# A change to a kernel

A Trainium2 kernel in raw Bass. Each change is traced through the code before it is run; then its result is given, and at the end why.

## The inputs

From the reference program:

~~~python
kernel_name = 'mk_perceiver_d1_seqx_r2_49ff15'
~~~

The reference program's inputs, by name, type and shape:

~~~text
x: float32 [1, 512, 512]
ctx_768: float32 [1, 8192, 384]
L0_xattn_Wq: float32 [512, 1024]
L0_xattn_Wk: float32 [384, 1024]
L0_xattn_Wv: float32 [384, 1024]
L0_xattn_Wo: float32 [1024, 512]
L0_xattn_bo: float32 [512]
L0_attn_Wq: float32 [512, 512]
L0_attn_Wk: float32 [512, 512]
L0_attn_Wv: float32 [512, 512]
L0_attn_Wo: float32 [512, 512]
L0_ffn_router_w: float32 [512, 8]
L0_ffn_w_in: float32 [8, 512, 512]
L0_ffn_b_in: float32 [8, 512]
L0_ffn_w_out: float32 [8, 512, 512]
L0_ffn_b_out: float32 [8, 512]
~~~

## The kernel

This version passes the check below. Parts that the changes do not touch are left out, as marked.

~~~python
import math
from contextlib import ExitStack
import concourse.bass as bass
import numpy as np
from concourse import mybir
F32 = mybir.dt.float32
F16 = mybir.dt.float16
ALU = mybir.AluOpType
ACT = mybir.ActivationFunctionType
X_AXIS = mybir.AxisListType.X
P = 128
D = 512
T = 512
QT = T // P
DT = D // P
EPS = 1e-5
NKEY = 8192
CTX = 384
CT = CTX // P
HX = 16
DH = 64
PAIRS = HX // 2
CHUNK = 2048
NCHUNK = NKEY // CHUNK
KB = CHUNK // P
DUOS = KB // 2
STEPS = 2 * DUOS
KT = CHUNK // 512
VW = 2 * DH + 1
CTX_SCALE = 16.0
W_SCALE = 256.0
KV_SCALE = 16.0
Q_SCALE = 16.0
P_SCALE = 256.0
M_UNIT = 64.0
KV_EVAC = KV_SCALE / (CTX_SCALE * W_SCALE)
EXP_SCALE = 1.0 / (Q_SCALE * KV_SCALE * math.sqrt(DH))
HS = 16
DS = D // HS
E = 8
# ... lines 41 to 70 stand in the diff
    for t in range(QT):
        i = nc.vector.bn_stats(stats[:, t, :], x[:, t, :])
    i.then_inc(ln_step, 1)
    dve.wait_ge(ln_step, 1)
    for t in range(QT):
        i = nc.vector.bn_aggr(mv[:, t, :], stats[:, t, :])
    i.then_inc(ln_step, 1)
    dve.wait_ge(ln_step, 2)
    nc.vector.tensor_scalar(rs[:, 0, :], mv[:, :, 1], EPS, None, ALU.add).then_inc(ln_step, 1)
    dve.wait_ge(root, 1)
    nc.vector.reciprocal(rs[:, 2, :], rs[:, 1, :]).then_inc(ln_step, 1)
    dve.wait_ge(ln_step, 4)
    nc.vector.tensor_tensor(rs[:, 3, :], rs[:, 2, :], rs[:, 2, :], ALU.mult).then_inc(ln_step, 1)
    dve.wait_ge(ln_step, 5)
    nc.vector.tensor_tensor(rs[:, 4, :], rs[:, 3, :], rs[:, 0, :], ALU.mult).then_inc(ln_step, 1)
    dve.wait_ge(ln_step, 6)
    nc.vector.tensor_scalar(rs[:, 5, :], rs[:, 4, :], -0.5, 1.5, ALU.mult, ALU.add).then_inc(ln_step, 1)
    dve.wait_ge(ln_step, 7)
    nc.vector.tensor_tensor(rs[:, 6, :], rs[:, 5, :], rs[:, 2, :], ALU.mult).then_inc(ln_step, 1)
    dve.wait_ge(ln_step, 8)
    for t in range(QT):
        i = nc.vector.tensor_scalar(xn[:, t, :], x[:, t, :], mv[:, t, 0:1], rs[:, 6, t:t + 1],
                                    ALU.subtract, ALU.mult)
# ... lines 94 to 96 left out
def prologue(nc, a, dram, keep):
    with ExitStack() as ctx:
        sb = lambda name, shape, dt=F32: ctx.enter_context(nc.sbuf_tensor(name, shape, dt))
        sem = lambda name: ctx.enter_context(nc.semaphore(name))
# ... lines 101 to 105 left out
        xnT = sb("xnT", [P, DT, T])
        wq = sb("wq", [P, DT, HX * DH])
        qout = sb("qout", [P, 2, T])
# ... lines 109 to 120 left out
        with nc.Block() as block:
            @block.sync
            def _(sp):
                sp.dma_start(x[:], a["x"][0].rearrange("(t p) d -> p t d", p=P)).then_inc(x_loaded, 16)
                sp.dma_start(wq[:], a["L0_xattn_Wq"].rearrange("(k p) n -> p k n", p=P)).then_inc(wq_loaded, 16)
                for n in range(NPIECE):
                    if n >= 2:
                        sp.wait_ge(ctx_lo, n - 1)
                    sp.dma_start(raw[:, n % 2], a["ctxT"].rearrange("(k p) n -> p k n", p=P)[
                        :, :, n * PIECE:(n + 1) * PIECE]).then_inc(raw_loaded[n % 2], 16)
            @block.gpsimd
            def _(pool):
# ... lines 133 to 135 left out
                for m in (keep.ident, keep.ident16):
                    nc.gpsimd.affine_select(out=m[:], in_=m[:], compare_op=ALU.not_equal, fill=1.0, base=0,
                                            pattern=[[-1, P]], channel_multiplier=1).then_inc(ident_set, 1)
            @block.scalar
            def _(act):
                act.wait_ge(ln_step, LN_VAR)
                nc.scalar.activation(rs[:, 1, :], rs[:, 0, :], ACT.Sqrt).then_inc(root, 1)
                for n in range(NPIECE):
                    act.wait_ge(raw_loaded[n % 2], 16 * (n // 2 + 1))
                    nc.scalar.activation(keep.ctx[:, 0, :, n * PIECE:(n + 1) * PIECE], raw[:, n % 2], ACT.Copy,
                                         scale=CTX_SCALE).then_inc(ctx_hi, 1)
                for n in range(PAIRS):
# ... lines 148 to 150 left out
                    nc.scalar.activation(qout[:, n % 2, :], ps[n % 4][:], ACT.Copy).then_inc(q_out, 1)
                    act.wait_ge(q_out, n + 1)
                    act.dma_start(dram.q[n], qout[:, n % 2, :]).then_inc(q_stored[n % 2], 16)
                for s in q_stored:
                    act.wait_ge(s, 16 * PAIRS // 2)
            @block.vector
            def _(dve):
# ... lines 158 to 162 left out
                for n in range(NPIECE):
                    dve.wait_ge(ctx_hi, n + 1)
                    nc.vector.scalar_tensor_tensor(
                        out=keep.ctx[:, 1, :, n * PIECE:(n + 1) * PIECE], in0=raw[:, n % 2], scalar=CTX_SCALE,
                        in1=keep.ctx[:, 0, :, n * PIECE:(n + 1) * PIECE], op0=ALU.mult,
                        op1=ALU.subtract).then_inc(ctx_lo, 1)
            @block.tensor
            def _(pe):
# ... lines 171 to 179 left out
                for n in range(PAIRS):
# ... lines 181 to 186 left out
def cross_attention(nc, a, dram, keep):
    with ExitStack() as ctx:
        sb = lambda name, shape, dt=F32: ctx.enter_context(nc.sbuf_tensor(name, shape, dt))
        sem = lambda name: ctx.enter_context(nc.semaphore(name))
        C = keep.ctx
        SA = sb("sa", [P, 2, 2, CHUNK], F16)
        SB = sb("sb", [P, 2, 2, CHUNK], F16)
        VT = sb("vt", [P, 2, KB, 2, VW], F16)
        QA = sb("qa", [P, 2, 2, T], F16)
        MB = sb("mb", [P, 2, 2, T], F16)
        w_raw = sb("w_raw", [P, 2, CT, P])
        w_hl = sb("w_hl", [P, 2, 2, CT, P], F16)
        q_raw = sb("q_raw", [P, T])
        p32 = sb("p32", [P, 2, 1024])
        ph = sb("ph", [P, RING, 1024], F16)
        pl = sb("pl", [P, RING, 1024], F16)
        acc = sb("acc", [P, 2, 2, 2, DH + 1])
        out = sb("out", [P, QT, 2, DH])
        rec = sb("rec", [P, 2, 2, 2])
        cmx = sb("cmx", [P, 2, QT, KT])
        cm = sb("cm", [P, 2, QT])
        m16 = sb("m16", [P, 2, 2, QT], F16)
        md = sb("md", [P, 2, QT])
        corr = sb("corr", [P, 2, 2, QT])
        ln_p = sb("ln_p", [P, 1])
        spair = [ctx.enter_context(nc.psum_tensor(f"scores{i}", [P, 2, 512], F32)) for i in range(2)]
        work = [ctx.enter_context(nc.psum_tensor(f"work{i}", [P, 512], F32)) for i in range(2)]
        O = ctx.enter_context(nc.psum_tensor("pv", [P, 2, 512], F32))
        O_view = O[:, :, 0:2 * VW].rearrange("p b (t n) -> p b t n", n=VW)
        scores_ready, exp_done, ph_ready = sem("scores_ready"), sem("exp_done"), sem("ph_ready")
        pl_ready, av_done, o_free = sem("pl_ready"), sem("av_done"), sem("o_free")
# ... lines 218 to 238 stand in the diff
                def load_w(p):
                    for n, w in enumerate(("wk_pairs", "wv_pairs")):
                        sp.dma_start(w_raw[:, n].rearrange("p k n -> p (k n)"),
                                     a[w][one_of(p)].rearrange("a p n -> (a p) n")).then_inc(w_loaded, 16)
                def load_q(p):
# ... lines 244 to 250 stand in the diff
                    sp.wait_ge(out_norm, p + 1)
                    sp.dma_start(dram.o[one_of(p)].rearrange("a p n -> (a p) n"),
                                 out[:].rearrange("p t h d -> p (t h d)")).then_inc(out_stored, 16)
                sp.sem_inc(out_stored, HEAD)
                load_w(0)
                load_q(0)
                with sp.Fori(0, PAIRS - 1) as p:
                    pair(p, False)
                pair(PAIRS - 1, True)
                sp.wait_ge(out_stored, 16 * PAIRS + HEAD)
            @block.gpsimd
            def _(pool):
                nc.gpsimd.memset(ln_p[:], math.log(P_SCALE)).then_inc(consts_set, 1)
                nc.gpsimd.memset(VT[:, :, :, :, DH:DH + 1], 1.0).then_inc(consts_set, 1)
                pool.wait_ge(consts_set, 2)
# ... lines 266 to 286 stand in the diff
                                                         w_hl[:, 1, w, k, :],
                                                         start=(k == 0 and (x, w) == (0, 0)),
# ... lines 289 to 296 stand in the diff
                        h = job[1]
                        pe.wait_ge(m_ready, 2 * item + h + 1)
                        for q in range(QT):
# ... lines 300 to 372 stand in the diff
                        for rows in (slice(0, DH), slice(DH, P)):
# ... lines 374 to 445 stand in the diff
                        rows = slice(h * DH, (h + 1) * DH)
# ... lines 447 to 455 stand in the diff
                        nc.vector.tensor_scalar(m16[:, par, h, :], cm[:, h, :], 1.0 / M_UNIT, None,
                                                ALU.mult).then_inc(m_ready, 1)
                        return
                    nc.vector.scalar_tensor_tensor(out=m16[:, par, h, :], in0=cm[:, h, :], scalar=1.0 / M_UNIT,
                                                   in1=m16[:, 1 - par, h, :], op0=ALU.mult,
                                                   op1=ALU.max).then_inc(m_ready, 1)
# ... lines 462 to 502 stand in the diff
                    if c == 0:
# ... lines 504 to 510 stand in the diff
                                scalar=corr[:, par, h, q:q + 1], in1=O_view[:, q // 2, q % 2, 0:DH + 1],
                                op0=ALU.mult, op1=ALU.add)
                    i.then_inc(o_part, 1)
                    dve.wait_ge(o_part, unit + 1)
                    for b in range(2):
# ... lines 516 to 561 stand in the diff
    angle = np.concatenate([angle, angle], axis=-1).T
    turn = np.zeros((P, P), np.float32)
    for n in range(P):
        d = n % DS
        if d < DS // 2:
            turn[n + DS // 2, n] = -1.0
        else:
            turn[n - DS // 2, n] = 1.0
    tile4 = lambda t: np.ascontiguousarray(np.tile(t, (P // DS, 1)).astype(np.float32))
    return tile4(np.cos(angle)), tile4(np.sin(angle)), turn
def self_attention(nc, a, dram, keep, x):
    with ExitStack() as ctx:
        sb = lambda name, shape, dt=F32: ctx.enter_context(nc.sbuf_tensor(name, shape, dt))
        sem = lambda name: ctx.enter_context(nc.semaphore(name))
        ident = keep.ident
        big = sb("big", [P, PAIRS, T])
        o_all = sb("o_all", [P, PAIRS, QT, P])
        wo_x = sb("wo_x", [P, PAIRS, D])
        bo = sb("bo", [P, D])
        xn = sb("xn_t", [P, QT, D])
        xT = sb("xT", [P, DT, T])
        w_at = {n: sb(f"w_{n}", [P, DT, D]) for n in ("Wq", "Wk", "Wv", "Wo")}
        cos, sin, turn, causal = sb("cos", [P, T]), sb("sin", [P, T]), sb("turn", [P, P]), sb("causal", [P, P])
        qk = sb("qk", [P, 2 * DT, T])
        v = sb("v", [P, QT, D])
        r0, r1, r2 = sb("r0", [P, T]), sb("r1", [P, T]), sb("r2", [P, T])
        pr = sb("pr", [P, 2, QT, T])
        pT = sb("pT", [P, 2, QT, T])
# ... lines 590 to 593 left out
        bank = [ctx.enter_context(nc.psum_tensor(f"bank{i}", [P, 512], F32)) for i in range(8)]
# ... lines 595 to 608 left out
        with nc.Block() as block:
            @block.sync
            def _(sp):
                for t in range(QT):
                    sp.dma_start(o_all[:, :, t, :], dram.o.rearrange("a p (t n) -> p a t n", t=QT)[:, :, t, :]
                                 ).then_inc(loaded["o"], 16)
                sp.dma_start(wo_x[:], a["L0_xattn_Wo"].rearrange("(k p) n -> p k n", p=P)).then_inc(loaded["wo_x"], 16)
                sp.dma_start(x[:], a["x"][0].rearrange("(t p) d -> p t d", p=P)).then_inc(loaded["x"], 16)
                sp.dma_start(bo[:], a["L0_xattn_bo"].rearrange("(o n) -> o n", o=1).broadcast_to([P, D])
                             ).then_inc(loaded["bo"], 16)
                for n in ("Wq", "Wk", "Wv", "Wo"):
                    sp.dma_start(w_at[n][:], a[f"attn_{n}T"].rearrange("(k p) n -> p k n", p=P)).then_inc(loaded[n], 16)
                for t, n in ((cos, "rope_cos"), (sin, "rope_sin"), (turn, "rope_turn"), (causal, "causal")):
                    sp.dma_start(t[:], a[n]).then_inc(loaded["rope"], 16)
            @block.tensor
            def _(pe):
                pe.wait_ge(loaded["o"], 16 * QT)
                for n in range(PAIRS):
                    if n >= 4:
                        pe.wait_ge(o_turned_out, n - 3)
                    for t in range(QT):
                        i = nc.tensor.transpose(bank[n % 4][:, t * P:(t + 1) * P], o_all[:, n, t, :], ident[:])
                    i.then_inc(o_turned, 1)
                pe.wait_ge(loaded["wo_x"], 16)
                pe.wait_ge(o_turned_out, PAIRS)
                for t in range(QT):
                    for k in range(PAIRS):
                        i = nc.tensor.matmul(bank[4 + t][:], oT[:, k, t * P:(t + 1) * P], wo_x[:, k, :],
                                             start=(k == 0), stop=(k == PAIRS - 1))
                    i.then_inc(y_ready, 1)
                pe.wait_ge(ln_step, LN_DONE)
                for d in range(DT):
                    for t in range(QT):
                        i = nc.tensor.transpose(bank[d][:, t * P:(t + 1) * P], xn[:, t, d * P:(d + 1) * P], ident[:])
                    i.then_inc(x_turned, 1)
                pe.wait_ge(x_turned_out, DT)
                for n in range(2 * DT):
# ... lines 646 to 651 left out
                    for k in range(DT):
                        i = nc.tensor.matmul(bank[4 + n % 4][:], w_at[name][:, k, m * P:(m + 1) * P], xT[:, k, :],
# ... lines 654 to 709 left out
            def _(act):
                act.wait_ge(ln_step, LN_VAR)
                nc.scalar.activation(rs[:, 1, :], rs[:, 0, :], ACT.Sqrt).then_inc(root, 1)
                for n in range(2 * DT):
                    act.wait_ge(proj, n + 1)
                    nc.scalar.activation(qk[:, n, :], bank[4 + n % 4][:], ACT.Copy).then_inc(proj_out, 1)
                for t in range(QT):
                    act.wait_ge(v_ready, t + 1)
                    nc.scalar.activation(v[:, t, :], bank[4 + t][:], ACT.Copy).then_inc(v_out, 1)
# ... lines 719 to 729 left out
                for n in range(HS):
# ... lines 731 to 737 left out
                    if n % 4 == 3:
                        act.wait_ge(av_ready, n // 4 + 1)
                        nc.scalar.activation(oT[:, n // 4, :], bank[6 + n // 4 % 2][:], ACT.Copy).then_inc(av_out, 1)
            @block.vector
            def _(dve):
                for n in range(PAIRS):
                    dve.wait_ge(o_turned, n + 1)
                    nc.vector.tensor_copy(oT[:, n, :], bank[n % 4][:]).then_inc(o_turned_out, 1)
# ... lines 746 to 751 left out
                for t in range(QT):
                    dve.wait_ge(y_ready, t + 1)
                    nc.vector.tensor_tensor(x[:, t, :], x[:, t, :], bank[4 + t][:], ALU.add).then_inc(x1_ready, 1)
                dve.wait_ge(x1_ready, 1 + QT)
                layer_norm_rows(nc, dve, x, xn, stats, mv, rs, ln_step, root)
                for d in range(DT):
                    dve.wait_ge(x_turned, d + 1)
                    nc.vector.tensor_copy(xT[:, d, :], bank[d][:]).then_inc(x_turned_out, 1)
                for n in range(2 * DT):
# ... lines 761 to 763 left out
                    nc.vector.tensor_tensor(r0[:], bank[n % 4][:], sin[:], ALU.mult).then_inc(rope_step, 1)
                    nc.vector.tensor_tensor(r1[:], qk[:, n, :], cos[:], ALU.mult).then_inc(rope_step, 1)
                    dve.wait_ge(rope_step, 2 * n + 2)
                    nc.vector.tensor_tensor(qk[:, n, :], r0[:], r1[:], ALU.add).then_inc(rope_done, 1)
                def soft(n):
# ... lines 769 to 780 left out
                    nc.vector.tensor_scalar(nb[:, n, :], mx[:, n, :], -1.0 / math.sqrt(DS), None,
                                            ALU.mult).then_inc(s_bias, 1)
# ... lines 783 to 795 left out
                for t in range(QT):
                    dve.wait_ge(z_ready, t + 1)
                    nc.vector.tensor_tensor(x[:, t, :], x[:, t, :], bank[t][:], ALU.add).then_inc(x2_ready, 1)
                dve.wait_ge(x2_ready, QT)
def experts(nc, a, keep, out, x):
    with ExitStack() as ctx:
        sb = lambda name, shape, dt=F32: ctx.enter_context(nc.sbuf_tensor(name, shape, dt))
        sem = lambda name: ctx.enter_context(nc.semaphore(name))
# ... lines 804 to 829 left out
        with nc.Block() as block:
            @block.sync
            def _(sp):
                def load(e, b, wait):
                    if wait:
                        sp.wait_ge(up_ready, HT * (e - 1))
                    sp.dma_start(w_in[:, b], a["L0_ffn_w_in"][one_of(e)].rearrange("e (k p) n -> p (e k) n", p=P)
                                 ).then_inc(in_loaded[b], 16)
                    if wait:
                        sp.wait_ge(down_ready, QT * (e - 1))
                    sp.dma_start(w_out[:, b], a["L0_ffn_w_out"][one_of(e)].rearrange("e (k p) n -> p (e k) n", p=P)
                                 ).then_inc(out_loaded[b], 16)
                for t, s in ((router, a["L0_ffn_router_w"].rearrange("(k p) n -> p k n", p=P)),
                             (b_in, a["b_in_columns"]), (b_out, a["L0_ffn_b_out"])):
                    sp.dma_start(t[:], s).then_inc(small_loaded, 16)
# ... lines 845 to 849 left out
                sp.wait_ge(down_out, QT * (E + 1))
                sp.dma_start(out[0].rearrange("(t p) d -> p t d", p=P), x[:]).then_inc(stored, 16)
                sp.wait_ge(stored, 16)
            @block.tensor
            def _(pe):
# ... lines 855 to 907 left out
            def _(act):
# ... lines 909 to 930 left out
            def _(dve):
# ... lines 932 to 941 left out
                nc.vector.tensor_scalar(lneg[:], lmax[:], -1.0, None, ALU.mult).then_inc(lg_step, 1)
# ... lines 943 to 959 left out
                nc.vector.tensor_tensor(gate[:], probs[:], left[:], ALU.subtract).then_inc(gates_ready, 1)
# ... lines 961 to 965 left out
                def add(e, column):
                    for t in range(QT):
                        dve.wait_ge(down_ready, QT * e + t + 1)
                        dve.wait_ge(down_out, QT * e + t + 1)
                        nc.vector.scalar_tensor_tensor(out=x[:, t, :], in0=down[t][:], scalar=gate[:, t, column],
                                                       in1=x[:, t, :], op0=ALU.mult, op1=ALU.add).then_inc(down_out, 1)
# ... lines 972 to 975 left out
def build(nc, a, out):
# ... lines 977 to 979 left out
    with ExitStack() as ctx:
        keep.ident = ctx.enter_context(nc.sbuf_tensor("ident", [P, P], F32))
        keep.ident16 = ctx.enter_context(nc.sbuf_tensor("ident16", [P, P], F16))
        with nc.sbuf_tensor("ctx_halves", [P, 2, CT, NKEY], F16) as keep.ctx:
# ... lines 984 to 1013 left out
~~~

## The check

Each version is built for the chip and then run in the instruction-level simulator with its race detector on. The run must end, and the outputs must be finite and agree with the reference within bounds. A version can fail by a data race, a semaphore race, a deadlock, NaN or inf, wrong values, a read of memory that it has not written, or a refusal by the build. The simulator fills memory that was never written with NaN and refuses most reads of bytes that still belong to an earlier tile.

## Change 1, to the kernel above

~~~diff
--- before.py
+++ after.py
@@ -41,30 +41,41 @@
 H = 512
 RING = 4
 HEAD = 4
+PSTEPS = NCHUNK * STEPS
+KV_KEYS = 256
+KV_JOBS = CHUNK // KV_KEYS
+LAG = 2
 def job_plan():
-    maxes = [[("M", h, q, k) for q in range(QT) for k in range(KT)] for h in range(2)]
-    a, b = maxes
-    steps = [[("K", k)] for k in range(KT)]
-    for v, n in zip(range(KT), (2, 2, 2, 1)):
-        steps.append([("V", v)] + [a.pop(0) for _ in range(n)])
-        if v < KT - 1:
-            steps.append([a.pop(0) for _ in range(3)])
-    steps[-1] += [b.pop(0)]
-    steps.append([b.pop(0) for _ in range(3)])
-    steps.append([("R", 0)] + [b.pop(0) for _ in range(2)])
-    steps += [[b.pop(0) for _ in range(3)] for _ in range(2)]
-    steps.append([b.pop(0) for _ in range(4)])
-    assert not a and not b and len(steps) == STEPS
+    steps = [[] for _ in range(STEPS)]
+    for t in range(KT):
+        for n in range(2):
+            steps[4 * t + n].append((("K", 2 * t + n), False))
+            steps[4 * t + 2 + n].append((("V", 2 * t + n), False))
+        at = [4 * t + 2, 4 * t + 2, 4 * t + 3, 4 * t + 3] if t < KT - 1 else [4 * t + 2] * 4
+        for q in range(QT):
+            steps[at[q]].append((("M", 0, q, t), False))
+        for q in range(QT):
+            s = 4 * t + 4 + q // 2
+            steps[s % STEPS].append((("M", 1, q, t), s >= STEPS))
+    steps[STEPS - 1].append((("R", 0), False))
+    steps[2].append((("R", 1), True))
+    for s in steps:
+        s.sort(key=lambda j: not j[1])
+        kv = [j for j in s if j[0][0] in "KV"]
+        rest = [j for j in s if j[0][0] not in "KV"]
+        s[:] = rest[:1] + kv + rest[1:]
     return steps
 PLAN = job_plan()
-JOBS = sum(map(len, PLAN)) + 1
-JOB_AT = {}
-for _step in PLAN:
-    for _job in _step:
-        JOB_AT[_job] = len(JOB_AT)
-JOB_AT[("R", 1)] = JOBS - 1
+JOBS = sum(map(len, PLAN))
+EARLY = [job for step in PLAN for job, late in step if not late]
+LATE = JOBS - len(EARLY)
+NUMBER = {job: n for n, (job, late) in enumerate(j for step in PLAN for j in step)}
+FIRST_NUMBER = {job: LATE + n for n, job in enumerate(EARLY)}
+LAST_NUMBER = {job: n for n, job in enumerate(j for step in PLAN for j, late in step if late)}
+KV_ORDER = {job: n for n, job in enumerate(j for j in EARLY if j[0] in "KV")}
 LAST_MAX = [("M", h, QT - 1, KT - 1) for h in range(2)]
-W_SPLIT_STEP = 12
+WK_STEP = STEPS - 2
+assert JOBS % 2 == 0
 def one_of(n):
     return slice(n, n + 1) if isinstance(n, int) else bass.ds(n, 1)
 def layer_norm_rows(nc, dve, x, xn, stats, mv, rs, ln_step, root):
@@ -218,21 +229,37 @@
         job_filled, job_free, out_stored = sem("job_filled"), sem("job_free"), sem("out_stored")
         hi_ready, corr_ready = sem("hi_ready"), sem("corr_ready")
         cm_ready, m_ready, md_ready = sem("cm_ready"), sem("m_ready"), sem("md_ready")
-        w_loaded, w_hi, w_split = sem("w_loaded"), sem("w_hi"), sem("w_split")
+        w_loaded, w_hi, w_split = sem("w_loaded"), [sem("wk_hi"), sem("wv_hi")], [sem("wk_split"), sem("wv_split")]
         q_loaded, q_hi, q_set = sem("q_loaded"), sem("q_hi"), sem("q_set")
         o_part, out_rec, out_norm = sem("o_part"), sem("out_rec"), sem("out_norm")
         consts_set = sem("consts_set")
         def after(n):
             return n + 1 + HEAD
-        def k_rows(h):
-            return (slice(0, DH), slice(DH, P)) if h == 0 else (slice(DH, P), slice(0, DH))
-        def chunk_steps(p, last):
-            for c in range(NCHUNK):
-                for d in range(STEPS):
-                    none = last and c == NCHUNK - 1
-                    yield c, d, p * NCHUNK + c, None if none else (c + 1) % NCHUNK
-        def corr_count(item_pair, c, h):
-            return (item_pair * (NCHUNK - 1) + c - 1) * 2 + h + 1
+        def early(item, job):
+            return item * JOBS + NUMBER[job]
+        def where(p, s, last):
+            c, d = divmod(s % PSTEPS, STEPS)
+            pair = p + s // PSTEPS
+            return pair, c, d, pair * NCHUNK + c, None if last and c == NCHUNK - 1 else (c + 1) % NCHUNK
+        def corr_count(pair, c, h):
+            return (pair * (NCHUNK - 1) + c - 1) * 2 + h + 1
+        def jobs_of(p, s, last):
+            pair, c, d, item, nxt = where(p, s, last)
+            number = NUMBER if nxt is not None else LAST_NUMBER
+            for job, late in PLAN[d]:
+                if late or nxt is not None:
+                    n = number[job]
+                    of = (pair, item, c) if late else (pair + 1 if nxt == 0 else pair, item + 1, nxt)
+                    yield ((item + 1) * JOBS + n, n % 2, job) + of
+        def run_pairs(eng, step, finish):
+            for s in range(LAG):
+                step(0, s, False)
+            with eng.Fori(0, PAIRS - 1) as p:
+                for s in range(LAG, PSTEPS + LAG):
+                    step(p, s, False)
+            for s in range(LAG, PSTEPS):
+                step(PAIRS - 1, s, True)
+            finish()
         with nc.Block() as block:
             @block.sync
             def _(sp):
@@ -244,7 +271,8 @@
                     sp.dma_start(q_raw[:], dram.q[one_of(p)].rearrange("a p n -> (a p) n")).then_inc(q_loaded, 16)
                 def pair(p, last):
                     if not last:
-                        sp.wait_ge(w_split, p + 1)
+                        for s in w_split:
+                            sp.wait_ge(s, p + 1)
                         load_w(p + 1)
                         sp.wait_ge(q_set, 2 * p + 2)
                         load_q(p + 1)
@@ -266,21 +294,19 @@
                 nc.gpsimd.memset(SB[DH:DH + 1], M_UNIT).then_inc(consts_set, 1)
             @block.tensor
             def _(pe):
-                def job(item, c, job):
-                    n = JOB_AT[job]
-                    W = work[n % 2]
-                    par = c % 2
-                    pe.wait_ge(job_free, after(item * JOBS + n - 2))
+                def fill(n, bank, job, item, c, k_done):
+                    W, par = work[bank], c % 2
+                    pe.wait_ge(job_free, after(n - 2))
                     if job[0] == "K":
-                        keys = slice(c * CHUNK + job[1] * 512, c * CHUNK + (job[1] + 1) * 512)
+                        keys = slice(c * CHUNK + job[1] * KV_KEYS, c * CHUNK + (job[1] + 1) * KV_KEYS)
                         for k in range(CT):
                             for w, x in [(0, 0), (0, 1), (1, 0)]:
-                                i = nc.tensor.matmul(W[:], w_hl[:, 0, w, k, :], C[:, x, k, keys],
+                                i = nc.tensor.matmul(W[:, 0:KV_KEYS], w_hl[:, 0, w, k, :], C[:, x, k, keys],
                                                      start=(k == 0 and (w, x) == (0, 0)),
                                                      stop=(k == CT - 1 and (w, x) == (1, 0)))
                     elif job[0] == "V":
-                        for b in range(4):
-                            k0 = c * CHUNK + (job[1] * 4 + b) * P
+                        for b in range(KV_KEYS // P):
+                            k0 = c * CHUNK + job[1] * KV_KEYS + b * P
                             for k in range(CT):
                                 for x, w in [(0, 0), (0, 1), (1, 0)]:
                                     i = nc.tensor.matmul(W[:, b * P:(b + 1) * P], C[:, x, k, k0:k0 + P],
@@ -289,8 +315,8 @@
                                                          stop=(k == CT - 1 and (x, w) == (1, 0)))
                     elif job[0] == "M":
                         _, h, q, kt = job
-                        if (q, kt) == (0, 0):
-                            pe.wait_ge(job_free, after(item * JOBS + JOB_AT[("K", KT - 1)]))
+                        if h == 0:
+                            pe.wait_ge(job_free, after(k_done(("K", 2 * kt + 1))))
                         i = nc.tensor.matmul(W[:], QA[:, par, h, q * P:(q + 1) * P],
                                              SA[:, par, h, kt * 512:(kt + 1) * 512], start=True, stop=True)
                     else:
@@ -300,73 +326,87 @@
                             i = nc.tensor.matmul(W[0:1, q * P:(q + 1) * P], m16[:, par, h, q:q + 1],
                                                  keep.ident16[:], start=True, stop=True)
                     i.then_inc(job_filled, 1)
-                def scores(item, c, d):
+                def scores(item, c, d, b, nxt):
                     g = item * STEPS + d
                     h, par = d // DUOS, c % 2
-                    if d % DUOS == 0:
-                        pe.wait_ge(job_free, after(item * JOBS + JOB_AT[("R", h)]))
-                    pe.wait_ge(exp_done, after(g - 2))
-                    for b in range(2):
-                        kb = (d % DUOS) * 2 + b
-                        nc.tensor.matmul(spair[d % 2][:, b, :], SA[:, par, h, kb * P:(kb + 1) * P],
-                                         QA[:, par, h, :], start=True, stop=False)
-                        i = nc.tensor.matmul(spair[d % 2][:, b, :], SB[0:DH + 1, par, h, kb * P:(kb + 1) * P],
-                                             MB[0:DH + 1, par, h, :], start=False, stop=True)
-                    i.then_inc(scores_ready, 1)
-                def weigh(item, c, d):
+                    if b == 0:
+                        if d == 0:
+                            pe.wait_ge(job_free, after(early(item, ("R", 0))))
+                        if d == DUOS:
+                            late = NUMBER if nxt is not None else LAST_NUMBER
+                            pe.wait_ge(job_free, after((item + 1) * JOBS + late[("R", 1)]))
+                        pe.wait_ge(exp_done, after(g - 2))
+                    kb = (d % DUOS) * 2 + b
+                    nc.tensor.matmul(spair[d % 2][:, b, :], SA[:, par, h, kb * P:(kb + 1) * P],
+                                     QA[:, par, h, :], start=True, stop=False)
+                    i = nc.tensor.matmul(spair[d % 2][:, b, :], SB[0:DH + 1, par, h, kb * P:(kb + 1) * P],
+                                         MB[0:DH + 1, par, h, :], start=False, stop=True)
+                    if b == 1:
+                        i.then_inc(scores_ready, 1)
+                def weigh(item, c, d, b):
                     g = item * STEPS + d
                     h, par, at = d // DUOS, c % 2, d % RING
-                    if d % DUOS == 0:
-                        pe.wait_ge(o_free, after(2 * item + h - 1))
-                    pe.wait_ge(pl_ready, after(g))
-                    for b in range(2):
-                        kb = (d % DUOS) * 2 + b
-                        for q in range(QT):
-                            o = (q % 2) * VW
-                            cols = slice(b * T + q * P, b * T + (q + 1) * P)
-                            nc.tensor.matmul(O[:, q // 2, o:o + VW], ph[:, at, cols], VT[:, par, kb, h, :],
-                                             start=(kb == 0 and q % 2 == 0), stop=False, skip_group_check=True)
-                            i = nc.tensor.matmul(O[:, q // 2, o:o + DH + 1], pl[:, at, cols],
-                                                 VT[:, par, kb, h, 0:DH + 1], start=False,
-                                                 stop=(kb == KB - 1), skip_group_check=True)
-                    i.then_inc(av_done, 1)
-                def pair(p, last):
-                    for c, d, item, nxt in chunk_steps(p, last):
-                        if d == 0:
-                            job(item, c, ("R", 1))
-                        scores(item, c, d)
-                        if nxt is not None:
-                            if nxt == 0 and d == 0:
-                                pe.wait_ge(w_split, p + 2)
-                            if nxt < 2 and d == KT:
-                                pe.wait_ge(q_set, 2 * p + (3 if nxt == 0 else 2))
-                            for j in PLAN[d]:
-                                job(item + 1, nxt, j)
-                        s = c * STEPS + d - 2
-                        if s >= 0:
-                            weigh(p * NCHUNK + s // STEPS, s // STEPS, s % STEPS)
-                    for d in (STEPS - 2, STEPS - 1):
-                        weigh(p * NCHUNK + NCHUNK - 1, NCHUNK - 1, d)
-                for s in (scores_ready, av_done, job_filled):
-                    pe.sem_inc(s, HEAD)
+                    if b == 0:
+                        if d % DUOS == 0:
+                            pe.wait_ge(o_free, after(2 * item + h - 1))
+                        pe.wait_ge(pl_ready, after(g))
+                    kb = (d % DUOS) * 2 + b
+                    for q in range(QT):
+                        o = (q % 2) * VW
+                        cols = slice(b * T + q * P, b * T + (q + 1) * P)
+                        nc.tensor.matmul(O[:, q // 2, o:o + VW], ph[:, at, cols], VT[:, par, kb, h, :],
+                                         start=(kb == 0 and q % 2 == 0), stop=False, skip_group_check=True)
+                        i = nc.tensor.matmul(O[:, q // 2, o:o + DH + 1], pl[:, at, cols],
+                                             VT[:, par, kb, h, 0:DH + 1], start=False,
+                                             stop=(kb == KB - 1), skip_group_check=True)
+                    if b == 1:
+                        i.then_inc(av_done, 1)
+                def step(p, s, last):
+                    pair, c, d, item, nxt = where(p, s, last)
+                    jobs = [(n, bank, job, it, ch, lambda k: (item + 1) * JOBS + NUMBER[k])
+                            for n, bank, job, _, it, ch in jobs_of(p, s, last)]
+                    if nxt == 0:
+                        if d < 3 and d % 2 == 0:
+                            pe.wait_ge(w_split[d // 2], pair + 2)
+                    if nxt is not None and nxt < 2 and d == 2:
+                        pe.wait_ge(q_set, 2 * pair + (3 if nxt == 0 else 2))
+                    scores(item, c, d, 0, nxt)
+                    for j in jobs[0:1]:
+                        fill(*j)
+                    scores(item, c, d, 1, nxt)
+                    for j in jobs[1:2]:
+                        fill(*j)
+                    lagging = None
+                    if s >= LAG:
+                        _, c2, d2, item2, _ = where(p, s - LAG, last)
+                        weigh(item2, c2, d2, 0)
+                    for j in jobs[2:3]:
+                        fill(*j)
+                    if s >= LAG:
+                        weigh(item2, c2, d2, 1)
+                    for j in jobs[3:]:
+                        fill(*j)
+                def finish():
+                    for d in range(STEPS - LAG, STEPS):
+                        for b in range(2):
+                            weigh(PAIRS * NCHUNK - 1, NCHUNK - 1, d, b)
+                for s, n in ((scores_ready, 0), (av_done, 0), (job_filled, LATE)):
+                    pe.sem_inc(s, HEAD + n)
                 pe.wait_ge(consts_set, 3)
-                pe.wait_ge(w_split, 1)
+                for s in w_split:
+                    pe.wait_ge(s, 1)
                 pe.wait_ge(q_set, 1)
-                for step in PLAN:
-                    for j in step:
-                        job(0, 0, j)
-                with pe.Fori(0, PAIRS - 1) as p:
-                    pair(p, False)
-                pair(PAIRS - 1, True)
+                for job in EARLY:
+                    n = FIRST_NUMBER[job]
+                    fill(n, n % 2, job, 0, 0, FIRST_NUMBER.__getitem__)
+                run_pairs(pe, step, finish)
             @block.scalar
             def _(act):
-                def w_high(p, first=False):
+                def w_high(n, p, job_number=None):
                     act.wait_ge(w_loaded, 32 * p + 32)
-                    if not first:
-                        act.wait_ge(job_filled, after((p * NCHUNK - 1) * JOBS + JOB_AT[("V", KT - 1)]))
-                    for n in range(2):
-                        i = nc.scalar.activation(w_hl[:, n, 0], w_raw[:, n], ACT.Copy, scale=W_SCALE)
-                    i.then_inc(w_hi, 1)
+                    if job_number is not None:
+                        act.wait_ge(job_filled, after(job_number))
+                    nc.scalar.activation(w_hl[:, n, 0], w_raw[:, n], ACT.Copy, scale=W_SCALE).then_inc(w_hi[n], 1)
                 def q_high(p, par):
                     act.wait_ge(q_loaded, 16 * p + 16)
                     for h in range(2):
@@ -374,72 +414,63 @@
                             i = nc.scalar.activation(QA[rows, par, h, :], q_raw[h * DH:(h + 1) * DH, :], ACT.Copy,
                                                      scale=Q_SCALE)
                     i.then_inc(q_hi, 1)
-                def job(p, item, c, job):
-                    n = JOB_AT[job]
-                    W = work[n % 2]
-                    par = c % 2
+                def drain(n, bank, job, pair, item, c):
+                    W, par = work[bank], c % 2
                     if job[0] == "K":
-                        keys = slice(job[1] * 512, (job[1] + 1) * 512)
-                        act.wait_ge(job_filled, after(item * JOBS + n))
-                        nc.scalar.activation(SA[0:DH, par, 0, keys], W[0:DH, :], ACT.Copy, scale=KV_EVAC)
-                        nc.scalar.activation(SB[0:DH, par, 0, keys], W[0:DH, :], ACT.Copy,
+                        keys = slice(job[1] * KV_KEYS, (job[1] + 1) * KV_KEYS)
+                        act.wait_ge(job_filled, after(n))
+                        nc.scalar.activation(SA[0:DH, par, 0, keys], W[0:DH, 0:KV_KEYS], ACT.Copy, scale=KV_EVAC)
+                        nc.scalar.activation(SB[0:DH, par, 0, keys], W[0:DH, 0:KV_KEYS], ACT.Copy,
                                              scale=KV_EVAC).then_inc(hi_ready, 1)
-                        nc.scalar.activation(SB[0:DH, par, 1, keys], W[DH:P, :], ACT.Copy, scale=KV_EVAC)
-                        nc.scalar.activation(SA[DH:P, par, 1, keys], W[DH:P, :], ACT.Copy,
+                        nc.scalar.activation(SB[0:DH, par, 1, keys], W[DH:P, 0:KV_KEYS], ACT.Copy, scale=KV_EVAC)
+                        nc.scalar.activation(SA[DH:P, par, 1, keys], W[DH:P, 0:KV_KEYS], ACT.Copy,
                                              scale=KV_EVAC).then_inc(hi_ready, 1)
                     elif job[0] == "V":
-                        act.wait_ge(job_filled, after(item * JOBS + n))
-                        v = VT[:, par, job[1] * 4:(job[1] + 1) * 4].rearrange("p k h n -> p (k h) n")
-                        nc.scalar.activation(v[:, :, 0:DH], W[:].rearrange("p (k n) -> p k n", n=DH), ACT.Copy,
-                                             scale=KV_EVAC).then_inc(hi_ready, 1)
+                        act.wait_ge(job_filled, after(n))
+                        v = VT[:, par, job[1] * 2:(job[1] + 1) * 2].rearrange("p k h n -> p (k h) n")
+                        nc.scalar.activation(v[:, :, 0:DH], W[:, 0:KV_KEYS].rearrange("p (k n) -> p k n", n=DH),
+                                             ACT.Copy, scale=KV_EVAC).then_inc(hi_ready, 2)
                     elif job[0] == "R" and c > 0:
                         h = job[1]
-                        act.wait_ge(md_ready, corr_count(p, c, h))
+                        act.wait_ge(md_ready, corr_count(pair, c, h))
                         nc.scalar.activation(corr[:, par, h, :], md[:, h, :], ACT.Exp,
                                              scale=M_UNIT * EXP_SCALE).then_inc(corr_ready, 1)
-                def step(g, d):
+                def step(p, s, last):
+                    pair, c, d, item, nxt = where(p, s, last)
+                    g = item * STEPS + d
                     act.wait_ge(scores_ready, after(g))
                     act.wait_ge(pl_ready, after(g - 2))
                     nc.scalar.activation(p32[:, d % 2, :], spair[d % 2][:].rearrange("p b n -> p (b n)"), ACT.Exp,
                                          bias=ln_p[:], scale=EXP_SCALE).then_inc(exp_done, 1)
-                def high(g, d):
+                    if nxt is not None and nxt < 2 and d == 0:
+                        act.wait_ge(scores_ready, after(item * STEPS - 1))
+                        q_high(pair + 1 if nxt == 0 else pair, nxt)
+                    if nxt == 0 and d == 0:
+                        w_high(1, pair + 1, early(item, ("V", KV_JOBS - 1)))
+                    for j in jobs_of(p, s, last):
+                        drain(*j)
+                    if nxt == NCHUNK - 1 and d == WK_STEP and not last:
+                        w_high(0, pair + 1, early(item + 1, ("K", KV_JOBS - 1)))
                     act.wait_ge(av_done, after(g - RING))
                     act.wait_ge(exp_done, after(g))
                     nc.scalar.activation(ph[:, d % RING, :], p32[:, d % 2, :], ACT.Copy).then_inc(ph_ready, 1)
-                def pair(p, last):
-                    for c, d, item, nxt in chunk_steps(p, last):
-                        g = item * STEPS + d
-                        step(g, d)
-                        if d == 0:
-                            job(p, item, c, ("R", 1))
-                        if nxt is not None:
-                            if nxt < 2 and d == 0:
-                                act.wait_ge(scores_ready, after(item * STEPS - 1))
-                                q_high(p + 1 if nxt == 0 else p, nxt)
-                            for j in PLAN[d]:
-                                job(p + 1 if nxt == 0 else p, item + 1, nxt, j)
-                            if nxt == NCHUNK - 1 and d == W_SPLIT_STEP and not last:
-                                w_high(p + 1)
-                        high(g, d)
                 for s in (exp_done, ph_ready):
                     act.sem_inc(s, HEAD)
                 act.wait_ge(consts_set, 3)
-                w_high(0, first=True)
+                w_high(0, 0)
+                w_high(1, 0)
                 q_high(0, 0)
-                for s in PLAN:
-                    for j in s:
-                        job(0, 0, 0, j)
-                with act.Fori(0, PAIRS - 1) as p:
-                    pair(p, False)
-                pair(PAIRS - 1, True)
+                for job in EARLY:
+                    n = FIRST_NUMBER[job]
+                    drain(n, n % 2, job, 0, 0, 0)
+                run_pairs(act, step, lambda: None)
             @block.vector
             def _(dve):
-                def w_low(p):
-                    dve.wait_ge(w_hi, p + 1)
-                    for n in range(2):
-                        i = nc.vector.scalar_tensor_tensor(out=w_hl[:, n, 1], in0=w_raw[:, n], scalar=W_SCALE,
-                                                           in1=w_hl[:, n, 0], op0=ALU.mult, op1=ALU.subtract)
-                    i.then_inc(w_split, 1)
+                def w_low(n, p):
+                    dve.wait_ge(w_hi[n], p + 1)
+                    nc.vector.scalar_tensor_tensor(out=w_hl[:, n, 1], in0=w_raw[:, n], scalar=W_SCALE,
+                                                   in1=w_hl[:, n, 0], op0=ALU.mult,
+                                                   op1=ALU.subtract).then_inc(w_split[n], 1)
                 def q_low(n, par):
                     dve.wait_ge(q_hi, n)
                     for h in range(2):
@@ -447,9 +478,9 @@
                         i = nc.vector.scalar_tensor_tensor(out=MB[0:DH, par, h, :], in0=q_raw[rows, :], scalar=Q_SCALE,
                                                            in1=QA[rows, par, h, :], op0=ALU.mult, op1=ALU.subtract)
                     i.then_inc(q_set, 1)
-                def new_maximum(p, item, c, h):
+                def new_maximum(n, pair, item, c, h):
                     par = c % 2
-                    dve.wait_ge(job_free, after(item * JOBS + JOB_AT[LAST_MAX[h]]))
+                    dve.wait_ge(job_free, after(n))
                     nc.vector.tensor_reduce(cm[:, h, :], cmx[:, h], X_AXIS, ALU.max).then_inc(cm_ready, 1)
                     dve.wait_ge(cm_ready, 2 * item + h + 1)
                     if c == 0:
@@ -462,41 +493,42 @@
                     dve.wait_ge(m_ready, 2 * item + h + 1)
                     nc.vector.tensor_tensor(md[:, h, :], m16[:, 1 - par, h, :], m16[:, par, h, :],
                                             ALU.subtract).then_inc(md_ready, 1)
-                def job(p, item, c, job):
-                    n = JOB_AT[job]
-                    W = work[n % 2]
-                    par = c % 2
+                def drain(n, bank, job, pair, item, c):
+                    W, par = work[bank], c % 2
+                    if job[0] in "KV":
+                        hi_count = (item * len(KV_ORDER) + KV_ORDER[job]) * 2
                     if job[0] == "K":
-                        keys = slice(job[1] * 512, (job[1] + 1) * 512)
+                        keys = slice(job[1] * KV_KEYS, (job[1] + 1) * KV_KEYS)
                         for h in range(2):
-                            hi, lo = k_rows(h)
-                            dve.wait_ge(hi_ready, item * 3 * KT + 2 * job[1] + h + 1)
+                            hi, lo = (slice(0, DH), slice(DH, P)) if h == 0 else (slice(DH, P), slice(0, DH))
+                            dve.wait_ge(hi_ready, hi_count + h + 1)
                             i = nc.vector.scalar_tensor_tensor(
-                                out=SA[lo, par, h, keys], in0=W[hi, :], scalar=KV_EVAC, in1=SA[hi, par, h, keys],
-                                op0=ALU.mult, op1=ALU.subtract)
+                                out=SA[lo, par, h, keys], in0=W[hi, 0:KV_KEYS], scalar=KV_EVAC,
+                                in1=SA[hi, par, h, keys], op0=ALU.mult, op1=ALU.subtract)
                         i.then_inc(job_free, 1)
                     elif job[0] == "V":
-                        dve.wait_ge(hi_ready, item * 3 * KT + 2 * KT + job[1] + 1)
-                        v = VT[:, par, job[1] * 4:(job[1] + 1) * 4].rearrange("p k h n -> p (k h) n")
+                        dve.wait_ge(hi_ready, hi_count + 2)
+                        v = VT[:, par, job[1] * 2:(job[1] + 1) * 2].rearrange("p k h n -> p (k h) n")
                         nc.vector.scalar_tensor_tensor(
-                            out=v[:, :, DH + 1:VW], in0=W[:].rearrange("p (k n) -> p k n", n=DH), scalar=KV_EVAC,
-                            in1=v[:, :, 0:DH], op0=ALU.mult, op1=ALU.subtract).then_inc(job_free, 1)
+                            out=v[:, :, DH + 1:VW], in0=W[:, 0:KV_KEYS].rearrange("p (k n) -> p k n", n=DH),
+                            scalar=KV_EVAC, in1=v[:, :, 0:DH], op0=ALU.mult, op1=ALU.subtract).then_inc(job_free, 1)
                     elif job[0] == "M":
                         _, h, q, kt = job
-                        dve.wait_ge(job_filled, after(item * JOBS + n))
+                        dve.wait_ge(job_filled, after(n))
                         nc.vector.tensor_reduce(cmx[:, h, q, kt:kt + 1], W[:], X_AXIS, ALU.max).then_inc(job_free, 1)
                         if job == LAST_MAX[h]:
-                            new_maximum(p, item, c, h)
+                            new_maximum(n, pair, item, c, h)
                     else:
                         h = job[1]
-                        dve.wait_ge(job_filled, after(item * JOBS + n))
+                        dve.wait_ge(job_filled, after(n))
                         nc.vector.tensor_scalar(MB[DH:DH + 1, par, h, :], W[0:1, :], -1.0, None,
                                                 ALU.mult).then_inc(job_free, 1)
-                def low(g, d):
+                def low(item, d):
+                    g = item * STEPS + d
                     dve.wait_ge(ph_ready, after(g))
                     nc.vector.tensor_tensor(pl[:, d % RING, :], p32[:, d % 2, :], ph[:, d % RING, :],
                                             ALU.subtract).then_inc(pl_ready, 1)
-                def gather(p, item, c, h):
+                def gather(pair, item, c, h):
                     unit = 2 * item + h
                     par = c % 2
                     dve.wait_ge(av_done, after(unit * DUOS + DUOS - 1))
@@ -504,7 +536,7 @@
                         for b in range(2):
                             i = nc.vector.tensor_copy(acc[:, h, b], O_view[:, b, :, 0:DH + 1])
                     else:
-                        dve.wait_ge(corr_ready, corr_count(p, c, h))
+                        dve.wait_ge(corr_ready, corr_count(pair, c, h))
                         for q in range(QT):
                             i = nc.vector.scalar_tensor_tensor(
                                 out=acc[:, h, q // 2, q % 2, :], in0=acc[:, h, q // 2, q % 2, :],
@@ -516,46 +548,51 @@
                         i = nc.vector.tensor_tensor(acc[:, h, b, :, 0:DH], acc[:, h, b, :, 0:DH],
                                                     O_view[:, b, :, DH + 1:VW], ALU.add)
                     i.then_inc(o_free, 1)
-                def finish_pair(p, item):
+                def finish_pair(pair, item):
                     dve.wait_ge(o_free, after(2 * item + 1))
                     nc.vector.reciprocal(rec[:], acc[:, :, :, :, DH]).then_inc(out_rec, 1)
-                    dve.wait_ge(out_rec, p + 1)
-                    dve.wait_ge(out_stored, 16 * p + HEAD)
+                    dve.wait_ge(out_rec, pair + 1)
+                    dve.wait_ge(out_stored, 16 * pair + HEAD)
                     for h in range(2):
                         for q in range(QT):
                             i = nc.vector.tensor_scalar(
                                 out[:, q, h, :], acc[:, h, q // 2, q % 2, 0:DH], rec[:, h, q // 2, q % 2:q % 2 + 1],
                                 1.0 / KV_SCALE, ALU.mult, ALU.mult)
                     i.then_inc(out_norm, 1)
-                def pair(p, last):
-                    for c, d, item, nxt in chunk_steps(p, last):
-                        if d == 0:
-                            job(p, item, c, ("R", 1))
-                        if nxt is not None:
-                            if nxt < 2 and d == 0:
-                                q_low(2 * p + (3 if nxt == 0 else 2), nxt)
-                            for j in PLAN[d]:
-                                job(p + 1 if nxt == 0 else p, item + 1, nxt, j)
-                            if nxt == NCHUNK - 1 and d == W_SPLIT_STEP and not last:
-                                w_low(p + 1)
-                        low(item * STEPS + d, d)
-                        if d == DUOS + 1:
-                            gather(p, item, c, 0)
-                        if d == 1 and c > 0:
-                            gather(p, item - 1, c - 1, 1)
-                    item = p * NCHUNK + NCHUNK - 1
-                    gather(p, item, NCHUNK - 1, 1)
-                    finish_pair(p, item)
-                for s in (pl_ready, o_free, job_free):
-                    dve.sem_inc(s, HEAD)
-                w_low(0)
+                def step(p, s, last):
+                    pair, c, d, item, nxt = where(p, s, last)
+                    if s >= 1:
+                        _, _, d1, item1, _ = where(p, s - 1, last)
+                        low(item1, d1)
+                    if nxt is not None and nxt < 2 and d == 0:
+                        q_low(2 * pair + (3 if nxt == 0 else 2), nxt)
+                    if nxt == 0 and d == 0:
+                        w_low(1, pair + 1)
+                    for j in jobs_of(p, s, last):
+                        drain(*j)
+                    if nxt == NCHUNK - 1 and d == WK_STEP and not last:
+                        w_low(0, pair + 1)
+                    if d == DUOS + LAG - 1:
+                        gather(pair, item, c, 0)
+                    if d == LAG - 1 and s >= STEPS:
+                        pair0, c0, _, item0, _ = where(p, s - STEPS, last)
+                        gather(pair0, item0, c0, 1)
+                        if c0 == NCHUNK - 1:
+                            finish_pair(pair0, item0)
+                def finish():
+                    item = PAIRS * NCHUNK - 1
+                    low(item, STEPS - 1)
+                    gather(PAIRS - 1, item, NCHUNK - 1, 1)
+                    finish_pair(PAIRS - 1, item)
+                for s, n in ((pl_ready, 0), (o_free, 0), (job_free, LATE)):
+                    dve.sem_inc(s, HEAD + n)
+                w_low(0, 0)
+                w_low(1, 0)
                 q_low(1, 0)
-                for s in PLAN:
-                    for j in s:
-                        job(0, 0, 0, j)
-                with dve.Fori(0, PAIRS - 1) as p:
-                    pair(p, False)
-                pair(PAIRS - 1, True)
+                for job in EARLY:
+                    n = FIRST_NUMBER[job]
+                    drain(n, n % 2, job, 0, 0, 0)
+                run_pairs(dve, step, finish)
 def rope_constants():
     inv = (np.float32(1.0) / np.float32(10000.0) ** (np.arange(0, DS, 2, dtype=np.float32) / np.float32(DS)))
     angle = np.outer(np.arange(T, dtype=np.float32), inv.astype(np.float32)).astype(np.float32)
~~~

### Trace

1. Hunks in order.
   - Constants and plan: KV_KEYS=256, KV_JOBS=8, LAG=2. Each job carries a `late` flag, and there are new number tables.
   - Semaphores and helpers: `w_hi` and `w_split` become lists. `early`, `where`, `jobs_of` and `run_pairs` are added.
   - Sync: waits for both `w_split` semaphores.
   - Tensor: `fill` uses 256 columns of `work` for K and V jobs. `scores` and `weigh` are split by `b`. `weigh` now lags across the pair boundary, and the preset of `job_filled` becomes HEAD+LATE.
   - Scalar: `w_high` per weight, `drain` on 256 keys, `hi_ready` +2 for a V job, and the `WK_STEP` split.
   - Vector: `low` runs one step late, `drain` replaces `job`, and `gather(...,1)` and `finish_pair` move into the next item.

2. The plan by hand.
   - Step 0: M1(0,3) late, K0, M1(1,3) late (numbers 0,1,2). Step 1: M1(2,3) late, K1, M1(3,3) late (3,4,5).
   - Step 2: R1 late, V0, M0(0,0), M0(1,0) (6..9). Step 3: 10..12. Steps 4 to 13 hold three jobs each, 13..42.
   - Step 14: M0(0,3), V6 and three more M0 (43..47). Step 15: R0=48, V7=49.
   - JOBS=50, LATE=5, EARLY=45, and 16+32+2=50 agrees. The assertion on an even count holds.

3. Do the compact numbers at the two ends fit the semaphores? `FIRST_NUMBER` runs 5..49. The preset is 4+5=9; job 5 raises it to 10, and `after(5)`=10. Its fill waits `job_free` >= `after(3)`=8, and job 6 waits for 9. The next job is (0+1)*50+0=50, which is the next count. In the last item (31) the late jobs are 1600+0..4, following 1599. Banks follow `n % 2` and 50 is even, so alternation never breaks. The M0 maximum of item 0 waits for `after(47)`=52, and 9+43=52. Closed.

4. Loop coverage. Steps 0 and 1 run first. The loop then runs s=2..65 for p=0..6, where s=64,65 are pair p+1, c=0, d=0,1. The tail runs s=2..63 for pair 7. Every step therefore occurs once. The lagging `weigh` covers s-2, and `finish` does d=14,15 of item 31. `low` covers s-1, so s=63 does d=14 and `finish` does d=15. `gather` for h=1 falls at s=17,33,49,65, and `finish` does the last. No unit is skipped or doubled.

5. K data. Can M read keys not yet drained? M0(q,kt) waits `job_free` for `K 2kt+1`; K 2kt+1 sits at step 4kt+1 and M0 at 4kt+2 or later. M1 has no wait but follows M0 of the same kt on the same in-order queue. K0 of item+1 overwrites `SA[..par']` at step 0, after the scores and late maxima of item-1, which used that half. Scalar waits on `job_filled` of that later fill. The Trainium skill states matmuls complete in program order, so the readers have finished.

6. V data. `VT[:, par']` is still read by `weigh(item-1, 15)` at step 1 of item. V0 for item+1 is filled at step 2, later on the same queue, and scalar waits for that fill. Does `weigh(item,0)` see V7? V7 is drained in the vector engine's step 15 of item-1, and `low(item,0)`, which raises `pl_ready`, comes after it. The shapes fit: `job[1]*2` blocks of two, times two heads, gives 4 rows of 64, against 256 columns of W.

7. `hi_ready`. K adds 1+1 and V adds 2, so `(item*16+KV_ORDER)*2` is the count before each job. K waits +1 and +2; V waits +2. The scalar engine does every increment. Is a step of 2 on a compute instruction legal? The Trainium skill lists compute semaphores as incremented by 1. `sem_inc(..., HEAD)` shows larger steps only on a separate instruction. This is a small remaining risk; no printed line refuses it.

8. Weights. The wk split for pair+1 is at c=2, d=14, after `K 7` of item+1 (step 13) is filled; the last K of c=3 is that one. The wv split is at c=3, d=0, after `early(item,V7)`, filled at step 15 before. The tensor engine waits `w_split[0] >= pair+2` at d=0 before K0 and `w_split[1]` at d=2 before V0. Initial count 1 plus one per pair gives 2 for pair 0. Sync reloads `w_raw` only after both. `not last` guards wk, and `nxt == 0` is never true in the final pair.

9. Queries. `q_high` at d=0 overwrites `QA[par nxt]`. Late M1 of the present item reads the other half. Item-1 is finished by the wait on `scores_ready` for item*16-1. M0 starts at d=2 behind `q_set` 2*pair+3 or +2. This closes.

10. Maxima and corrections. Order on the vector queue is h0 of item (step 14 before), h1 of item (step 1), then h0 of item+1, so `2*item+h+1` holds for `cm_ready` and `m_ready`. Suspicion: at step 1 of item+1 `new_maximum` writes `md[:,1]` before `gather(item,1)` waits `corr_ready`. Has scalar finished reading the old `md`? It read it in the R1 drain at step 2 of item, ahead of V0's activation. The vector engine waited V0's `hi_ready` there, and scalar is strict FIFO. The read is ordered. `corr[par,1]` is rewritten only at step 2 of item+2, after a later `md_ready`.

11. Scores and R. h=0 waits R0 (number 48, after K7). At d=8 it waits R1, (item+1)*50+6, or +4 from `LAST_NUMBER` in the last item. Both match step 2.

12. Deadlock at the tight steps.
    - Step 2: the R1 fill stands before the second half of scores and waits `m_ready` from the vector engine's step 1. That step needs `ph_ready` of step 0, scalar's K1 drain (scores 1) and the step-1 fills, none from step 2.
    - Step 1: `gather` needs `weigh` of d=15, whose `low` ran in the vector engine's step 0. Tensor's third job needs only the first one's drain, which precedes the gather.
    - Step 15: R0 waits the step-14 maximum, already filled.
    - Step 14: the fourth job waits V6's drain, for which scalar needs scores 14 and `pl_ready` 12, both available.
    - Scalar step g waits `av_done` g-4, issued at tensor step g-2, and `pl_ready` g-2, issued in vector step g-1. No cycle appears.

13. Output. `finish_pair` at s=65 waits `out_stored` 16*pair+4. Sync in iteration `pair` has issued its weight loads after `w_split` and its q load after `q_set` 2*pair+2, and then waits `out_norm`. `acc[:,0]` is next overwritten at d=9, later. `weigh(item,0)` at step 2 waits `o_free` from the step-1 gather, and `weigh` d=8 at step 10 waits the one at step 9.

14. PSUM. The K drain lets vector read W[0:64] while scalar reads W[64:128], which are different quadrants. V is read by scalar, then by vector after `hi_ready`. Splitting `scores` and `weigh` by `b` puts fills between them, but those go to the `work` banks, so open accumulation bits in `spair` and `O` are untouched.

15. Weighing. No fault was found. The riskiest access is the rewrite of `md[:,1]` ahead of the gather, closed by `dve.wait_ge(hi_ready, hi_count + 2)` behind scalar's in-order R1 read. Next is the `then_inc(hi_ready, 2)` form. The forecast is that the version passes.

Verdict before the run: it passes the check (chance of passing: 87 in 100).

### Result

The version passed the check.

## Why change 1 passed

A near version deadlocked:

~~~text
DeadlockException: Deadlock detected!
simulate(): machine quiescent with 47 timeline(s) still parked — deadlock:
  core 0 I-10311: parked on SemWait { wait: SyncWait { sync_type: semaphore, id: 121, ant_name: Some("job_filled"), wait_mode: sem_ge_imm, wait_value: Some(1607), wait_reg: None }, receive_overhead_ns: 7 }
  core 0 I-10409: parked on SemWait { wait: SyncWait { sync_type: semaphore, id: 96, ant_name: Some("barrier_Pool_Activation_PE_DVE_SP_gather"), wait_mode: sem_ge_imm, wait_value: Some(4), wait_reg: None }, receive_overhead_ns: 8 }
[cut]
~~~

From that version to this one (the hunks that bear on the fault; 3 others are left out):

~~~diff
--- before.py
+++ after.py
@@ -72,4 +72,5 @@
 NUMBER = {job: n for n, (job, late) in enumerate(j for step in PLAN for j in step)}
 FIRST_NUMBER = {job: LATE + n for n, job in enumerate(EARLY)}
+LAST_NUMBER = {job: n for n, job in enumerate(j for step in PLAN for j, late in step if late)}
 KV_ORDER = {job: n for n, job in enumerate(j for j in EARLY if j[0] in "KV")}
 LAST_MAX = [("M", h, QT - 1, KT - 1) for h in range(2)]
@@ -245,9 +246,10 @@
         def jobs_of(p, s, last):
             pair, c, d, item, nxt = where(p, s, last)
+            number = NUMBER if nxt is not None else LAST_NUMBER
             for job, late in PLAN[d]:
-                if late:
-                    yield (item + 1) * JOBS + NUMBER[job], job, pair, item, c
-                elif nxt is not None:
-                    yield (item + 1) * JOBS + NUMBER[job], job, (pair + 1 if nxt == 0 else pair), item + 1, nxt
+                if late or nxt is not None:
+                    n = number[job]
+                    of = (pair, item, c) if late else (pair + 1 if nxt == 0 else pair, item + 1, nxt)
+                    yield ((item + 1) * JOBS + n, n % 2, job) + of
         def run_pairs(eng, step, finish):
             for s in range(LAG):
@@ -332,5 +334,6 @@
                             pe.wait_ge(job_free, after(early(item, ("R", 0))))
                         if d == DUOS:
-                            pe.wait_ge(job_free, after(early(item + 1, ("R", 1))))
+                            late = NUMBER if nxt is not None else LAST_NUMBER
+                            pe.wait_ge(job_free, after((item + 1) * JOBS + late[("R", 1)]))
                         pe.wait_ge(exp_done, after(g - 2))
                     kb = (d % DUOS) * 2 + b
@@ -361,6 +364,6 @@
                 def step(p, s, last):
                     pair, c, d, item, nxt = where(p, s, last)
-                    jobs = [(n, NUMBER[job] % 2, job, it, ch, lambda k: (item + 1) * JOBS + NUMBER[k])
-                            for n, job, _, it, ch in jobs_of(p, s, last)]
+                    jobs = [(n, bank, job, it, ch, lambda k: (item + 1) * JOBS + NUMBER[k])
+                            for n, bank, job, _, it, ch in jobs_of(p, s, last)]
                     if nxt == 0:
                         if d < 3 and d % 2 == 0:
@@ -445,6 +448,6 @@
                     if nxt == 0 and d == 0:
                         w_high(1, pair + 1, early(item, ("V", KV_JOBS - 1)))
-                    for n, job, pr, it, ch in jobs_of(p, s, last):
-                        drain(n, NUMBER[job] % 2, job, pr, it, ch)
+                    for j in jobs_of(p, s, last):
+                        drain(*j)
                     if nxt == NCHUNK - 1 and d == WK_STEP and not last:
                         w_high(0, pair + 1, early(item + 1, ("K", KV_JOBS - 1)))
@@ -566,6 +569,6 @@
                     if nxt == 0 and d == 0:
                         w_low(1, pair + 1)
-                    for n, job, pr, it, ch in jobs_of(p, s, last):
-                        drain(n, NUMBER[job] % 2, job, pr, it, ch)
+                    for j in jobs_of(p, s, last):
+                        drain(*j)
                     if nxt == NCHUNK - 1 and d == WK_STEP and not last:
                         w_low(0, pair + 1)
~~~

The weak place is the tail of item 31. There `nxt` is None, so only the five late jobs run. The waits count jobs through `after(n)`, that is n+5, so job numbers must have no gaps. `number = NUMBER if nxt is not None else LAST_NUMBER` gives 1600 to 1604, following 1599.

The near version kept `NUMBER` for them: 1600, 1602, 1603, 1605, 1606. Job 1599 leaves `job_filled` at 1604, the first late fill makes it 1605 and the second 1606. The drain of that second job, `("M", 1, 1, 3)`, waits for `after(1602)` = 1607, the value in the message.

The third fill could raise the count to 1607, but it waits `job_free` >= `after(1601)` = 1606. That needs the second drain, so the cycle closes. The parked instruction is likely the vector engine's, since only its drain waits on `job_filled` for an M job. The wait at the gather barrier is likely a consequence.

`scores` needed the same table: the old wait for R1 was `after(1606)` = 1611, while five jobs end at 1609. Banks come from `n % 2`, so they alternate with the compact numbers. The deciding rule, gapless counting, comes from the code.

The trace in hindsight. The forecast was right. Step 3 decided it, by checking that the last late jobs are "1600+0..4, following 1599"; step 11 added the R1 wait with "+4 from `LAST_NUMBER`". The near version broke on exactly these counts. 

Step 7's doubt about `then_inc(hi_ready, 2)` is settled for the build and the simulator only; the skill's overview says compute semaphores increment by 1, and a simulator pass does not settle the chip. Step 15 ranks the `md[:,1]` rewrite as riskiest; its ordering holds. No step rests on left-out lines.

To carry over. When jobs from the next item share one running counter and the last item drops some of them, renumber the remainder without gaps, and check every fill, drain, bank choice and outside wait against the count actually reached.
